# A change to a kernel

A Trainium2 kernel in raw Bass. Each change is traced through the code before it is run; then its result is given, and at the end why.

## The inputs

From the reference program:

~~~python
kernel_name = 'mk_lm_tower_d1_tok_ids1024_r4_c5c45f'
~~~

The reference program's inputs, by name, type and shape:

~~~text
x: int32 [64, 128]
L0_tok_token_table: float32 [12500, 128]
L0_tok_op_table: float32 [10, 128]
L0_tok_var_table: float32 [10, 128]
L0_tok_const_table: float32 [10, 128]
L0_tok_struct_table: float32 [10, 128]
L0_tok_special_table: float32 [12460, 128]
L0_attn_W_qkv: float32 [256, 768]
L0_attn_b_qkv: float32 [768]
L0_attn_W_proj: float32 [256, 256]
L0_attn_b_proj: float32 [256]
L0_ffn_sim_matrix: float32 [256, 16]
L0_ffn_gates: float32 [16]
L0_ffn_q_proj: float32 [16, 256, 128]
L0_ffn_k_proj: float32 [16, 256, 128]
L0_ffn_v_proj: float32 [16, 256, 128]
L0_ffn_o_proj: float32 [16, 128, 256]
~~~

## The kernel

This version passes the check below. Parts that the changes do not touch are left out, as marked.

~~~python
from contextlib import ExitStack
import concourse.bass as bass
from concourse import mybir
F32 = mybir.dt.float32
F32R = mybir.dt.float32r
I32 = mybir.dt.int32
U32 = mybir.dt.uint32
ALU = mybir.AluOpType
ACT = mybir.ActivationFunctionType
AX_X = mybir.AxisListType.X
P = 128
LN_EPS = 1e-5
NORM_EPS = 1e-12
DEN_EPS = 1e-6
MASKED = -1.0e30
P1_STEPS = ["ids_picked", "ln1_stats", "ln1_moments", "ln2_stats", "ln2_moments", "roots_eps", "roots",
            "x1_normed", "x1_turned", "x1_T", "qk_product", "v_product", "qk_negative", "qk_exp", "v_copied",
            "phi", "phi_q_turned", "kv_product", "phi_q_T", "kv_masked", "attn_sums", "attn_den", "attn_z",
            "attn", "h2", "x2_normed", "x2_energy", "x2_turned", "x2_T", "logits_product", "logits",
            "top_values", "top_indices", "is_two", "top_two", "gate_mask", "gate_negmax", "gate_exp",
            "gate_sum", "gate_rsum", "routing", "pair_weights", "rank_product", "ranks", "position",
            "position_index", "position_kept", "count"]
P2_STEPS = ["pair_turned", "pair_hi", "pair_lo", "pair_product", "pair_copied"]
DENSE_STEPS = ["dense_stats", "dense_moments", "dense_eps", "dense_root", "dense_x2", "dense_turned", "dense_hi", "dense_lo"]
P3_STEPS = ["pair_picked", "first_row", "qkv_sum", "heads_turned", "heads_T", "scores", "scores_masked",
            "scores_negmax", "probs", "probs_rsum", "o_weights", "probs_turned", "probs_T", "ao_product",
            "aoT_hi", "aoT_lo", "v_sum", "out_sum"]
class Tile:
    def __init__(self, c, j=None, turns=None):
        self.c, self.j = c, j
        self.p, self.q = c % 2, c % 4
        self.t = c if j is None else j * 4 + c
        self.half = c // 2 if j is None else j * 2 + c // 2
        self.quarter = c // 4 if j is None else j + c // 4
        self.turns, self.eighth = turns, None
        if turns is not None or j is None:
            self.eighth = c // 8 if j is None else turns + c // 8
    def shift(self, k):
        return Tile(self.c + k, self.j, self.turns)
    @property
    def exists(self):
        return self.j is not None or self.c >= 0
    def inside(self, n):
        return self.j is not None or 0 <= self.c < n
def run(eng, step, first, last, low, high, turn=4):
    for c in range(first, low):
        step(Tile(c))
    with eng.Fori(0, (high + 1 - low) // turn) as j:
        for k in range(turn):
            step(Tile(low + k, j) if turn == 4 else Tile(low + k, j * 2, j))
    for c in range(high + 1, last + 1):
        step(Tile(c))
def build(nc, x, token_table, op_table, var_table, const_table, struct_table, special_table,
          W_qkv, b_qkv, W_proj, b_proj, sim_matrix, gates, q_proj, k_proj, v_proj, o_proj, out):
    B, T = x.shape
    HALF = token_table.shape[1]
    C = 2 * HALF
    CH = C // P
    E = gates.shape[0]
    HD = q_proj.shape[2]
    Y = 3 * HD
    D = 16
    HG = P // D
    G = C // P
    KVW = P + 2
    NUMW = P + HG
    N_SMALL = sum(t.shape[0] for t in (op_table, var_table, const_table, struct_table))
    N_SPECIAL = special_table.shape[0]
    SCALE = float(HD) ** -0.5
    REGION = (B + 1) * T
    PAIR_TILES = 2 * B + E
    BIAS_ROWS = 33
    OSLOT = E // 2
    POOL_SLOTS = (0, 3, 6)
    DVE_SLOTS = [s for s in range(OSLOT) if s not in POOL_SLOTS]
    assert T == P and HD == P and C == 2 * P and E == 16 and B == 4 * E and PAIR_TILES % 8 == 0
    small = nc.dram_tensor("small_table", [N_SMALL, HALF], F32, kind="Internal").ap()
    sorted_x = nc.dram_tensor("sorted_x", [E * REGION + E * P, C], F32, kind="Internal").ap()
    sorted_y = nc.dram_tensor("sorted_y", [PAIR_TILES * P, Y], F32, kind="Internal").ap()
    h2_rows = nc.dram_tensor("h2_rows", [B, T, C], F32, kind="Internal").ap()
    with ExitStack() as ctx:
        def sb(name, shape, dt=F32):
            return ctx.enter_context(nc.sbuf_tensor(name, shape, dt))
        def sem(name):
            return ctx.enter_context(nc.semaphore(name))
        def sems(name, n):
            return [sem(f"{name}{i}") for i in range(n)]
        ident = sb("ident", [P, P])
        causal = sb("causal", [P, P])
        head_mask = sb("head_mask", [P, P])
        head_of_row = sb("head_of_row", [P, HG])
        earlier = sb("earlier", [P, P])
        ones = sb("ones", [P, P])
        ones_r = sb("ones_r", [P, P], F32R)
        earlier_r = sb("earlier_r", [P, P], F32R)
        zeros = sb("zeros", [P, C])
        minus_half = sb("minus_half", [P, E])
        eps = sb("eps", [P, 3])
        expert_no = sb("expert_no", [P, E])
        region_start = sb("region_start", [P, E])
        tile_no = sb("tile_no", [P, 2])
        tile_row = sb("tile_row", [P, 2])
        waiter = sb("waiter", [P, 8])
        bias = sb("bias", [BIAS_ROWS, 3 * C], F32R)
        gate_bias = sb("gate_bias", [P, E])
        gate_tmp = sb("gate_tmp", [P, E])
        ids_rows = sb("ids_rows", [B, T], I32)
        ids_rows_f = sb("ids_rows_f", [B, T])
        ids_f = sb("ids_f", [P, B])
        ids_low = sb("ids_low", [P, B])
        ids = sb("ids", [P, B, 2], U32)
        ids_now = [sb(f"ids_now{q}", [P, 2], U32) for q in range(4)]
        w_attn = sb("w_attn", [P, CH, 3 * C])
        raw = [sb(f"raw{p}", [P, C]) for p in range(2)]
        wq = [sb(f"wq_{n}", [P, E, CH, Y], F32R) for n in ("hi", "lo")]
        wo = [sb(f"wo_{n}", [P, E, C], F32R) for n in ("hi", "lo")]
        sim = sb("sim", [P, CH, E])
# ... lines 118 to 138 left out
        zden = sb("zden", [P, G, HG])
        attn = sb("attn", [P, C])
        squares = sb("squares", [P, C])
        logits = sb("logits", [P, E])
# ... lines 143 to 168 left out
        tiles_f = sb("tiles_f", [P, E])
        tiles_cum = sb("tiles_cum", [P, E])
        before = sb("before", [P, E])
        full = sb("full", [P, 2, 2, E])
        n_full = sb("n_full", [P, 2, 2])
        y_shift = sb("y_shift", [P, E])
        y_step = sb("y_step", [P, E])
        tab_tmp = sb("tab_tmp", [P, 4])
        tab_i = sb("tab_i", [1, 2, 2 * P], I32)
        fill_i = sb("fill_i", [1, E], I32)
        flag_f = sb("flag_f", [1, 1])
        flag_i = sb("flag_i", [1, 1], I32)
        row_x = sb("row_x", [P, 4, C])
        row_y = sb("row_y", [P, 4, Y])
        split = [[sb(f"split_{n}{q}", [P, CH, P], F32R) for n in ("hi", "lo")] for q in range(4)]
        h = [h4[:, q, :] for q in range(4)] + [row_x[:, q, :] for q in range(4)]
        x_buf = [row_x[:, q, :] for q in range(4)] + [b[:, c * C:(c + 1) * C] for b in (phi, qk_neg) for c in range(2)]
        y_buf = row_y, w_attn[:, :, :].rearrange("p c n -> p (c n)").rearrange("p (q y) -> p q y", y=Y)
        qkv = [w_attn[:, :, :].rearrange("p c n -> p (c n)")[:, q * Y:(q + 1) * Y] for q in range(4)]
        pair_now = [sb(f"pair_now{q}", [P, 2], U32) for q in range(4)]
        headsT = x1T[:, :].rearrange("p (a t) -> p a t", a=2)
        sc, pr = attn[:, 0:P], attn[:, P:2 * P]
        prT = pqT[:, 0, :]
        acc_v = [[x1, squares], [qk_e[:, 0:C], qk_e[:, C:2 * C]]]
        acc_p = [x2T, qk_neg[:, 0:C]]
        sneg = sb("sneg", [P, 1])
        psumm = sb("psumm", [P, 2])
        rwo = [sb(f"rwo{p}", [P, E]) for p in range(2)]
        o_part = [h4[:, 0:2, :], h4[:, 2:4, :],
                  phi[:, :].rearrange("p (j c) -> p j c", j=2)]
        aoT = [[w[:, 0, :] for w in split[p]] for p in range(2)]
        banks = [ctx.enter_context(nc.psum_tensor(f"bank{b}", [P, 512], F32)) for b in range(8)]
        ps_x1, ps_qk, ps_v, ps_pq, ps_kvb, ps_sumb, ps_x2, ps_gate = banks
        ps_kv = ps_kvb[:, 0:G * KVW].rearrange("p (g n) -> p g n", g=G)
        ps_sums = ps_sumb[:, 0:G * NUMW].rearrange("p (g n) -> p g n", g=G)
        ps_rank = ps_gate[:, E:3 * E]
        ps_turn, ps_y = banks[0:2], banks[2:6]
        ps_o = banks[0:4]
        ps_heads, ps_score, ps_prob, ps_ao = banks[4:8]
        done = {s: sem(s) for s in P1_STEPS + P2_STEPS + DENSE_STEPS + P3_STEPS}
        rows_gathered = sems("rows_gathered", 4)
        special_gathered = sems("special_gathered", 4)
        scattered = sems("scattered", 4)
# ... lines 212 to 251 left out
        N_CONSTS = 17
        def after(eng, step, tile):
            if tile.exists:
                eng.wait_ge(done[step] if isinstance(step, str) else step, tile.t + 1)
        def landed_half(eng, by_parity, tile, dmas=1):
            if tile.exists:
                eng.wait_ge(by_parity[tile.p], tile.half * (16 * dmas) + 16 * dmas)
        def landed_quarter(eng, by_four, tile, dmas=1):
            if tile.exists:
                eng.wait_ge(by_four[tile.q], tile.quarter * (16 * dmas) + 16 * dmas)
        def product_done(eng, tile, s):
            if tile.exists:
                eng.wait_ge(o_product, tile.t * OSLOT + s + 1)
        def scaled_done(eng, tile, s):
            if tile.exists:
                eng.wait_ge(o_scaled, tile.t * len(POOL_SLOTS) + POOL_SLOTS.index(s) + 1)
        def pooled_done(eng, tile, s):
            if tile.exists:
                eng.wait_ge(o_pooled, tile.t * (2 * len(POOL_SLOTS) - 1) + 2 * POOL_SLOTS.index(s) + 1)
        def added_done(eng, tile, s, n=1):
            if tile.exists:
                eng.wait_ge(o_added, tile.t * (2 * len(DVE_SLOTS)) + 2 * DVE_SLOTS.index(s) + 1 + n)
        def y_landed(eng, tile):
            if tile.exists:
                eng.wait_ge(y_stored[tile.c % 8 // 2], tile.eighth * 16 + 16)
        def run1(eng, step):
            run(eng, step, -7, B, 8, B - 9, turn=8)
        def run2(eng, step):
            run(eng, step, -8, PAIR_TILES, 8, PAIR_TILES - 9, turn=8)
        def run3(eng, step):
            run(eng, step, -4, B, 4, B - 5)
        def fill_regions(eng, half):
            eng.wait_ge(fill_ready, 1)
            n = E // 2
            at = nc.values_load_multi_w_load_instructions(
                fill_i[0:1, half * n:(half + 1) * n], engines=(eng.engine,), min_val=0, max_val=E * REGION - P)[1]
            for row in at:
                eng.dma_start(sorted_x[bass.ds(row, P), :], zeros[:, :]).then_inc(regions_filled, 16)
        def every_tile(eng, step):
            step(0, True)
            with eng.Fori(1, B) as t:
                step(t, False)
        def branch(eng, sorted_way, dense_way):
            eng.wait_ge(tables_ready, 1)
            flag = eng.value_load(flag_i[0:1, 0:1], min_val=0, max_val=1)
            with eng.If(flag < 1):
                sorted_way()
            with eng.Else():
                dense_way()
        def quarter_of(split_weights, tile):
            one = bass.ds(tile.quarter, 1)
            if tile.q == 3:
                return split_weights[1][:, one, :].rearrange("p e n -> p (e n)")
            return split_weights[0][:, one, :, tile.q * HD:(tile.q + 1) * HD].rearrange("p e c n -> p (e c) n")
        def like(tile, raw_buf):
            return raw_buf[:, :] if tile.q == 3 else raw_buf[:, :].rearrange("p (c n) -> p c n", c=CH)
# ... lines 308 to 325 left out
            def step1(i):
                tile = i.shift(1)
                if tile.inside(B):
                    after(sp, weights_lo, tile.shift(-2))
                    one = bass.ds(tile.quarter, 1)
                    if tile.q == 3:
                        src = o_proj[one].rearrange("e h c -> h (e c)")
                    else:
                        src = (q_proj, k_proj, v_proj)[tile.q][one].rearrange("e (c p) h -> p (e c) h", p=P)
                    sp.dma_start(like(tile, raw[tile.p]), src).then_inc(raw_loaded[tile.p], 16)
                tile = i.shift(2)
                if tile.inside(B):
                    after(sp, "h2", tile)
                    sp.dma_start(h2_rows[tile.t], h2[tile.p][:, :]).then_inc(h2_stored[tile.p], 16)
# ... lines 340 to 376 left out
                def token_tile(t, first):
                    if not first:
                        sp.wait_ge(done["dense_x2"], t)
                    sp.dma_start(row_x[:, 1, :], h2_rows[t]).then_inc(dense_loaded, 16)
                    sp.wait_ge(dense_added, t * E + E)
                    sp.dma_start(sorted_y[bass.ds(t * T, T), :], row_y[:, 0, :]).then_inc(dense_stored, 16)
# ... lines 383 to 386 left out
            def step3(i):
                tile = i.shift(1)
                if tile.inside(B):
                    added_done(sp, tile.shift(-2), DVE_SLOTS[0], 0)
                    sp.dma_start(row_x[:, tile.p, :], h2_rows[tile.t]).then_inc(h2_loaded[tile.p], 16)
                tile = i.shift(-1)
                if tile.inside(B):
                    after(sp, "out_sum", tile)
                    sp.dma_start(out[tile.t], row_x[:, 2 + tile.p, :]).then_inc(stored[tile.p], 16)
# ... lines 396 to 399 left out
        def _(pool):
            pool.memset(ident[:, :], 0.0).then_inc(ident_ready, 1)
            pool.memset(bias_raw, 0.0).then_inc(bias_cleared, 1)
            pool.wait_ge(ident_ready, 1)
            pool.affine_select(out=ident[:, :], in_=ident[:, :], compare_op=ALU.not_equal, fill=1.0, base=0,
                               pattern=[[-1, P]], channel_multiplier=1).then_inc(ident_ready, 1)
            pool.memset(causal[:, :], 0.0).then_inc(consts_base, 1)
            pool.memset(head_mask[:, :], 1.0).then_inc(consts_base, 1)
            pool.memset(head_of_row[:, :], 1.0).then_inc(consts_base, 1)
# ... lines 409 to 418 left out
            pool.iota(expert_no[:, :], pattern=[[1, E]], base=0, channel_multiplier=0,
                      allow_small_or_imprecise_dtypes=True).then_inc(consts_ready, 1)
            pool.iota(tile_no[:, :], pattern=[[P, 2]], base=0, channel_multiplier=1,
                      allow_small_or_imprecise_dtypes=True).then_inc(consts_ready, 1)
            pool.iota(tile_row[:, :], pattern=[[P * P, 2]], base=0, channel_multiplier=P,
                      allow_small_or_imprecise_dtypes=True).then_inc(consts_ready, 1)
            pool.iota(region_start[:, :], pattern=[[REGION, E]], base=0, channel_multiplier=0,
                      allow_small_or_imprecise_dtypes=True).then_inc(consts_ready, 1)
            pool.wait_ge(consts_base, 4)
            pool.affine_select(out=causal[:, :], in_=causal[:, :], compare_op=ALU.is_ge, fill=MASKED, base=0,
# ... lines 429 to 445 left out
            def take_wait():
                n = waits_taken[0] % 8
                waits_taken[0] += 1
                pool.tensor_tensor(waiter[:, n:n + 1], ones[:, 0:1], ones[:, 0:1], ALU.add)
            def offsets(index):
                return bass.IndirectOffsetOnAxis(ap=index, axis=0)
            def step1(i):
                if i.j is None and i.c == -5:
                    pool.wait_ge(setup_v, 4)
                    pool.tensor_tensor(sim_inv[:, :], sim_norm[:, :], minus_half[:, :], ALU.pow
                                       ).then_inc(setup_p, 1)
                gather, small_rows, scatter = i.shift(7), i.shift(6), i.shift(-1)
                ln1, ln2, norm = i.shift(4), i.shift(1), i
                rooted = ln1.inside(B) or ln2.inside(B) or norm.inside(B)
                if rooted:
                    if small_rows.inside(B):
                        landed_quarter(pool, special_gathered, small_rows)
                    for t, step in ((ln1, "ln1_moments"), (ln2, "ln2_moments"), (norm, "x2_energy")):
                        if t.inside(B):
                            after(pool, step, t)
                    pool.tensor_tensor(roots_eps[i.p][:, :], moments[i.p][:, :, 1], eps[:, :], ALU.add
                                       ).then_inc(done["roots_eps"], 1)
                if gather.inside(B):
                    pool.tensor_copy(ids_now[gather.q][:, :],
                                     ids[:, bass.ds(gather.t, 1), :].rearrange("p o n -> p (o n)")
                                     ).then_inc(done["ids_picked"], 1)
                    after(pool, "ids_picked", gather)
                if rooted:
                    after(pool, "roots_eps", i.shift(4))
                    pool.tensor_tensor(roots[i.p][:, :], roots_eps[i.p][:, :], minus_half[:, 0:3], ALU.pow
                                       ).then_inc(done["roots"], 1)
                elif small_rows.inside(B):
                    landed_quarter(pool, special_gathered, small_rows)
                if small_rows.inside(B):
                    pool.indirect_dma_start(out=h[small_rows.c % 8][:, HALF:C], out_offset=None, in_=small,
                                            in_offset=offsets(ids_now[small_rows.q][:, 0:1]),
                                            bounds_check=N_SMALL - 1, oob_is_err=False
                                            ).then_inc(rows_gathered[small_rows.q], 16)
                if gather.inside(B):
                    pool.indirect_dma_start(out=h[gather.c % 8][:, HALF:C], out_offset=None, in_=special_table,
                                            in_offset=offsets(ids_now[gather.q][:, 1:2]),
                                            bounds_check=N_SPECIAL - 1, oob_is_err=False
                                            ).then_inc(special_gathered[gather.q], 16)
                    pool.indirect_dma_start(out=h[gather.c % 8][:, 0:HALF], out_offset=None, in_=token_table,
                                            in_offset=offsets(ids_now[gather.q][:, 0:1])
                                            ).then_inc(rows_gathered[gather.q], 16)
                if scatter.inside(B):
                    after(pool, "position_index", scatter)
                    take_wait()
                    for n in range(2):
                        pool.indirect_dma_start(out=sorted_x, out_offset=offsets(position_u[scatter.q][:, n:n + 1]),
                                                in_=x2[scatter.q][:, :], in_offset=None
                                                ).then_inc(scattered[scatter.q], 16)
# ... lines 499 to 502 left out
            def sorted_way():
# ... lines 504 to 506 left out
                for e in range(1, E):
                    if e > 2:
                        pool.wait_ge(pairs_placed, count - 1)
                    pool.tensor_scalar(term[e % 2], rows, float(e * REGION), y_step[:, e:e + 1],
                                       ALU.is_ge, ALU.mult).then_inc(pairs_placed, 1)
                    pool.wait_ge(pairs_placed, count + 1)
                    pool.tensor_tensor(total, rows if e == 1 else total, term[e % 2], ALU.add
                                       ).then_inc(pairs_placed, 1)
                    count += 2
# ... lines 516 to 518 left out
            def dense_way():
                def token_tile(t, first):
                    pool.wait_ge(done["dense_moments"], t + 1)
                    pool.tensor_tensor(roots_eps[0][:, 0:1], moments[0][:, 0, 1:2], eps[:, 0:1], ALU.add
                                       ).then_inc(done["dense_eps"], 1)
                    pool.wait_ge(done["dense_eps"], t + 1)
                    pool.tensor_tensor(roots[0][:, 0:1], roots_eps[0][:, 0:1], minus_half[:, 0:1], ALU.pow
                                       ).then_inc(done["dense_root"], 1)
# ... lines 527 to 529 left out
                for n in range(2):
                    pool.iota(pair_at[:, :, n], pattern=[[T, B]], base=0, channel_multiplier=1,
                              allow_small_or_imprecise_dtypes=True).then_inc(pairs_placed, 1)
                pool.wait_ge(pairs_placed, 4)
            branch(pool, sorted_way, dense_way)
            pool.wait_ge(y_ready, 1)
            def add_part(tile, s):
# ... lines 537 to 539 left out
                if k == 0:
                    after(pool, "out_sum", tile.shift(-2))
                    scaled_done(pool, tile, s)
                    pool.tensor_tensor(acc[:, :], part[:, 0, :], part[:, 1, :], ALU.add).then_inc(o_pooled, 1)
                    return
                pooled_done(pool, tile, POOL_SLOTS[k - 1])
                scaled_done(pool, tile, s)
                pool.tensor_tensor(acc[:, :], part[:, 0, :], acc[:, :], ALU.add).then_inc(o_pooled, 1)
                pool.wait_ge(o_pooled, tile.t * (2 * len(POOL_SLOTS) - 1) + 2 * k)
                pool.tensor_tensor(acc[:, :], part[:, 1, :], acc[:, :], ALU.add).then_inc(o_pooled, 1)
            def step3(i):
                tile = i.shift(4)
                if tile.inside(B):
                    pool.tensor_copy(pair_now[tile.q][:, :],
                                     pair_at[:, bass.ds(tile.t, 1), :].rearrange("p o n -> p (o n)")
                                     ).then_inc(done["pair_picked"], 1)
                    after(pool, "pair_picked", tile)
                    after(pool, "qkv_sum", tile.shift(-2))
                    take_wait()
                    for n in range(2):
                        pool.indirect_dma_start(out=row_y[:, 2 * tile.p + n, :], out_offset=None, in_=sorted_y,
                                                in_offset=offsets(pair_now[tile.q][:, n:n + 1])
                                                ).then_inc(pairs_gathered[tile.p], 16)
                if i.inside(B):
                    for s in POOL_SLOTS:
                        add_part(i, s)
            run3(pool, step3)
        @block.scalar
        def _(act):
            act.wait_ge(inputs_loaded, 64)
            act.activation(gate_bias[:, :], gate_tmp[:, :], ACT.Exp, scale=-1.0).then_inc(setup_a, 1)
            act.copy(bias[:, :], bias_raw).then_inc(setup_a, 1)
            act.wait_ge(consts_ready, N_CONSTS)
            act.copy(earlier_r[:, :], earlier[:, :])
            act.copy(ones_r[:, :], ones[:, :]).then_inc(setup_a, 1)
            def step1(i):
                tile = i.shift(3)
                if tile.inside(B):
                    after(act, "qk_product", tile)
                    act.activation(qk_neg[:, :], ps_qk[:, :], ACT.Relu, scale=-1.0
                                   ).then_inc(done["qk_negative"], 1)
                    after(act, "qk_negative", tile)
                    act.activation(qk_e[:, :], qk_neg[:, :], ACT.Exp, scale=-1.0).then_inc(done["qk_exp"], 1)
                tile = i.shift(4)
                if tile.inside(B):
                    after(act, "x1_turned", tile)
                    act.copy(x1T[:, :], ps_x1[:, 0:C]).then_inc(done["x1_T"], 1)
                tile = i.shift(1)
                if tile.inside(B):
                    after(act, "x2_normed", tile)
                    act.activation(squares[:, :], x2[tile.q][:, :], ACT.Square,
                                   accum_out=moments[i.shift(1).p][:, 2, 1:2]).then_inc(done["x2_energy"], 1)
                tile = i.shift(3)
                if tile.inside(B):
                    after(act, "v_product", tile)
                    act.copy(vx[:, :, 0:P], ps_v[:, 0:C].rearrange("p (g n) -> p g n", g=G)
                             ).then_inc(done["v_copied"], 1)
                tile = i.shift(1)
                if tile.inside(B):
                    after(act, "x2_turned", tile)
                    act.copy(x2T[:, :], ps_x2[:, 0:C]).then_inc(done["x2_T"], 1)
                tile = i.shift(3)
                if tile.inside(B):
                    after(act, "phi_q_turned", tile)
                    act.copy(pqT[:, :, :].rearrange("p g t -> p (g t)"), ps_pq[:, 0:C]
                             ).then_inc(done["phi_q_T"], 1)
                tile = i
                if tile.inside(B):
                    after(act, "gate_negmax", tile)
                    act.activation(gexp[:, :], gated[:, :], ACT.Exp, bias=gneg[:, 0:1]
                                   ).then_inc(done["gate_exp"], 1)
                if i.inside(B):
                    landed_half(act, raw_loaded, i)
                    act.copy(quarter_of((wq[0], wo[0]), i), like(i, raw[i.p])).then_inc(weights_hi, 1)
            run1(act, step1)
            fill_regions(act, 1)
            def sorted_way():
                def step2(i):
                    tile = i.shift(2)
                    if tile.inside(PAIR_TILES):
                        after(act, "pair_product", tile.shift(-4))
                        after(act, "pair_turned", tile)
                        act.copy(split[tile.q][0][:, :, :].rearrange("p c t -> p (c t)"),
                                 ps_turn[tile.p][:, 0:C]).then_inc(done["pair_hi"], 1)
                    if i.inside(PAIR_TILES) and i.p:
                        y_landed(act, i.shift(-8))
                        after(act, "pair_copied", i.shift(-1))
                        after(act, "pair_product", i)
                        act.copy(y_buf[i.c % 8 // 4][:, i.q, :], ps_y[i.q][:, 0:Y]).then_inc(done["pair_copied"], 1)
                run2(act, step2)
            def dense_way():
                def token_tile(t, first):
                    act.wait_ge(done["dense_turned"], t + 1)
                    act.copy(split[0][0][:, :, :].rearrange("p c t -> p (c t)"), ps_turn[0][:, 0:C]
                             ).then_inc(done["dense_hi"], 1)
                every_tile(act, token_tile)
            branch(act, sorted_way, dense_way)
            def scale_slot(tile, s):
                k = POOL_SLOTS.index(s)
                if k == 0:
                    after(act, "o_weights", tile)
                pooled_done(act, tile.shift(-1), s)
                product_done(act, tile, s)
                part, ps = o_part[k], ps_o[s % len(ps_o)]
                for j in range(2):
                    e = 2 * s + j
                    last = act.mul(part[:, j, :], ps[:, j * C:(j + 1) * C], rwo[tile.p][:, e:e + 1])
                last.then_inc(o_scaled, 1)
            def step3(i):
                tile = i.shift(1)
                if tile.inside(B):
                    after(act, "scores_negmax", tile)
                    act.activation(pr[:, :], sc[:, :], ACT.Exp, bias=sneg[:, 0:1], accum_out=psumm[:, 0:1]
                                   ).then_inc(done["probs"], 1)
                if i.inside(B):
                    scale_slot(i, POOL_SLOTS[0])
                tile = i.shift(2)
                if tile.inside(B):
                    after(act, "heads_turned", tile)
                    act.copy(headsT[:, :, :].rearrange("p a t -> p (a t)"), ps_heads[:, 0:2 * P]
                             ).then_inc(done["heads_T"], 1)
                tile = i.shift(1)
                if tile.inside(B):
                    after(act, "probs_turned", tile)
                    act.copy(prT[:, :], ps_prob[:, 0:P]).then_inc(done["probs_T"], 1)
                    product_done(act, tile.shift(-2), OSLOT - 1)
                    after(act, "ao_product", tile)
                    act.copy(aoT[tile.p][0], ps_ao[:, 0:P]).then_inc(done["aoT_hi"], 1)
                if i.inside(B):
                    scale_slot(i, POOL_SLOTS[1])
                tile = i.shift(3)
                if tile.inside(B):
                    landed_half(act, pairs_gathered, tile, dmas=2)
                    act.mul(qkv[tile.q][:, :], row_y[:, 2 * tile.p, :],
                            pair_w[:, bass.ds(tile.t, 1), 0:1].rearrange("p o n -> p (o n)")
                            ).then_inc(done["first_row"], 1)
                if i.inside(B):
                    scale_slot(i, POOL_SLOTS[2])
            run3(act, step3)
        @block.vector
        def _(dve):
            def ln_moments(tile, n, src, mv):
                dve.bn_stats(stats[:, n - 1, :], src).then_inc(done[f"ln{n}_stats"], 1)
                after(dve, f"ln{n}_stats", tile)
# ... lines 684 to 687 left out
            dve.wait_ge(setup_own, 1)
            dve.tensor_scalar(ids_low[:, :], ids_f[:, :], float(N_SMALL), float(2 ** 22), ALU.is_lt, ALU.mult
                              ).then_inc(setup_own, 1)
            dve.wait_ge(setup_own, 2)
            dve.tensor_copy(ids[:, :, 0], ids_f[:, :])
            dve.scalar_tensor_tensor(ids[:, :, 1], ids_f[:, :], float(N_SMALL), ids_low[:, :],
                                     ALU.subtract, ALU.add).then_inc(setup_v, 1)
            dve.wait_ge(inputs_loaded, 64)
            dve.tensor_tensor(sim_sq[:, :, :], sim[:, :, :], sim[:, :, :], ALU.mult).then_inc(setup_v, 1)
            dve.wait_ge(setup_t, 2)
            dve.tensor_scalar(sim_norm[:, :], ps_qk[:, 0:E], NORM_EPS, None, ALU.add).then_inc(setup_v, 1)
            dve.wait_ge(setup_a, 2)
            last_row = slice(BIAS_ROWS - 1, BIAS_ROWS)
            dve.tensor_tensor(bias[last_row, :], bias_raw[last_row, :], bias[last_row, :].bitcast(F32),
                              ALU.subtract).then_inc(setup_v, 1)
            dve.tensor_scalar(gate_tmp[:, :], gate_bias[:, :], 1.0, None, ALU.add).then_inc(setup_own, 1)
            dve.wait_ge(setup_own, 3)
            dve.reciprocal(gate_bias[:, :], gate_tmp[:, :]).then_inc(setup_own, 1)
# ... lines 706 to 708 left out
            def carry():
                dve.tensor_copy(tab_tmp[:, 0:1], ones[:, 0:1])
            def step1(i):
                if i.j is None and i.c == -4:
                    dve.wait_ge(setup_p, 1)
                    dve.tensor_tensor(simn[:, :, :], sim[:, :, :],
                                      sim_inv[:, :].unsqueeze(1).broadcast_to([P, CH, E]), ALU.mult
                                      ).then_inc(setup_v, 1)
                x1_tile, x2_tile, attn_tile, phi_tile, ln1_tile = [i.shift(k) for k in (4, 1, 2, 3, 5)]
                last_tile = i.shift(-1)
                if last_tile.inside(B):
                    after(dve, "rank_product", last_tile)
                    dve.tensor_tensor(ranks[:, :], ps_rank[:, 0:E], next_row[:, :], ALU.add
                                      ).then_inc(done["ranks"], 1)
                    after(dve, "routing", last_tile)
                    now = routing[:, bass.ds(last_tile.t, 1), :].rearrange("p o e -> p (o e)")
                    for n, mine in enumerate((is_one, is_two)):
                        last = dve.scalar_tensor_tensor(
                            picked[:, 2 + n, :], now, 1.0, mine[:, :], ALU.mult, ALU.mult,
                            accum_out=pair_w[:, bass.ds(last_tile.t, 1), n:n + 1].rearrange("p o n -> p (o n)"))
                    last.then_inc(done["pair_weights"], 1)
                    after(dve, "ranks", last_tile)
                    dve.tensor_tensor(next_row[:, :], ps_rank[:, E:2 * E], next_row[:, :], ALU.add
                                      ).then_inc(done["count"], 1)
                    for n, mine in enumerate((is_one, is_two)):
                        last = dve.scalar_tensor_tensor(picked[:, n, :], ranks[:, :], 1.0, mine[:, :], ALU.mult,
                                                        ALU.mult, accum_out=position[:, n:n + 1])
                    last.then_inc(done["position"], 1)
                if ln1_tile.inside(B):
# ... lines 738 to 749 left out
                if x1_tile.inside(B):
                    dve.tensor_scalar(x1[:, :], h[x1_tile.c % 8], moments[i.p][:, 0, 0:1], roots[i.p][:, 0:1],
                                      ALU.subtract, ALU.mult).then_inc(done["x1_normed"], 1)
                if x2_tile.inside(B):
                    landed_quarter(dve, scattered, x2_tile.shift(-4), dmas=2)
# ... lines 755 to 759 left out
                if i.inside(B):
                    after(dve, "logits_product", i)
                    dve.scalar_tensor_tensor(logits[:, :], ps_gate[:, 0:E], roots[i.p][:, 2:3], gate_bias[:, :],
                                             ALU.mult, ALU.subtract).then_inc(done["logits"], 1)
                elif ln1_tile.inside(B):
                    carry()
# ... lines 766 to 775 left out
                if i.inside(B):
                    after(dve, "logits", i)
                    dve.tensor_scalar(gated[:, :], logits[:, :], 0.0, None, ALU.max)
                    dve.max(top[:, :], logits[:, :]).then_inc(done["top_values"], 1)
                if attn_tile.inside(B):
                    after(dve, "attn_den", attn_tile)
# ... lines 782 to 787 left out
                if attn_tile.inside(B):
                    after(dve, "attn_z", attn_tile)
                    dve.tensor_tensor(attn[:, :].rearrange("p (g h d) -> p g h d", g=G, d=D),
                                      ps_sums[:, :, 0:P].rearrange("p g (h d) -> p g h d", d=D),
                                      zden[:, :, :].unsqueeze(3).broadcast_to([P, G, HG, D]), ALU.mult
                                      ).then_inc(done["attn"], 1)
                if i.inside(B):
                    dve.max_index(top_at[:, :], top[:, :], logits[:, :]).then_inc(done["top_indices"], 1)
# ... lines 796 to 798 left out
                    after(dve, "attn", attn_tile)
# ... lines 800 to 821 left out
                if i.inside(B):
                    after(dve, "top_two", i)
                    dve.scalar_tensor_tensor(gmask[:, :], top_two[:, :].bitcast(F32), idle[:, 0:1], active[:, :],
                                             ALU.mult, ALU.max).then_inc(done["gate_mask"], 1)
                    after(dve, "gate_mask", i)
                    after(dve, "gate_exp", i)
                    dve.scalar_tensor_tensor(gsel[:, :], gexp[:, :], 1.0, gmask[:, :], ALU.mult, ALU.mult,
                                             accum_out=gsum[:, 0:1]).then_inc(done["gate_sum"], 1)
                if phi_tile.inside(B):
                    after(dve, "kv_product", phi_tile)
# ... lines 832 to 836 left out
                if i.inside(B):
# ... lines 838 to 840 left out
                    after(dve, "gate_rsum", i)
                    dve.tensor_scalar(now, gsel[:, :], gsum[:, 1:2], None, ALU.mult).then_inc(done["routing"], 1)
                if i.inside(B):
                    after(dve, weights_hi, i)
# ... lines 845 to 849 left out
            def link(ins):
                chain[0] += 1
                ins.then_inc(table_v, 1)
                dve.wait_ge(table_v, chain[0])
# ... lines 854 to 861 left out
            def over_tiles(t):
                return t[:, :].unsqueeze(1).broadcast_to([P, 2, E])
# ... lines 864 to 870 left out
            link(dve.scalar_tensor_tensor(tab[:, :, 1], n_full[:, 0, :], float(REGION), tab_tmp[:, 0:2],
                                          ALU.mult, ALU.add))
            link(dve.tensor_tensor(before[:, :], tiles_cum[:, :], tiles_f[:, :], ALU.subtract))
            link(dve.scalar_tensor_tensor(y_shift[:, :], before[:, :], float(P), region_start[:, :], ALU.mult,
                                          ALU.subtract))
            link(dve.tensor_tensor(y_step[:, 1:E], y_shift[:, 1:E], y_shift[:, 0:E - 1], ALU.subtract))
            dve.wait_ge(table_t, 1)
            link(dve.tensor_reduce(flag_f[:, :], ps_qk[0:1, 0:P], AX_X, ALU.max))
            link(dve.tensor_scalar(flag_i[:, :], flag_f[:, :], 0.0, None, ALU.is_gt))
            dve.wait_ge(table_t, 2)
# ... lines 881 to 883 left out
                def step2(i):
                    tile = i.shift(2)
                    if tile.inside(PAIR_TILES):
                        after(dve, "pair_hi", tile)
                        hi, lo = [w[:, :, :].rearrange("p c t -> p (c t)") for w in split[tile.q]]
                        dve.tensor_tensor(lo, ps_turn[tile.p][:, 0:C], hi.bitcast(F32), ALU.subtract
                                          ).then_inc(done["pair_lo"], 1)
                    if i.inside(PAIR_TILES) and not i.p:
                        y_landed(dve, i.shift(-8))
                        after(dve, "pair_copied", i.shift(-1))
                        after(dve, "pair_product", i)
                        dve.tensor_copy(y_buf[i.c % 8 // 4][:, i.q, :], ps_y[i.q][:, 0:Y]).then_inc(done["pair_copied"], 1)
                run2(dve, step2)
            def dense_way():
                def token_tile(t, first):
# ... lines 899 to 907 left out
                    dve.tensor_scalar(row_x[:, 0, :], row_x[:, 1, :], moments[0][:, 0, 0:1], roots[0][:, 0:1],
                                      ALU.subtract, ALU.mult).then_inc(done["dense_x2"], 1)
                    dve.tensor_copy(rwo[0][:, :], now)
                    dve.wait_ge(done["dense_hi"], t + 1)
# ... lines 912 to 914 left out
                    for e in range(E):
# ... lines 916 to 919 left out
                        if e == 0:
                            dve.wait_ge(done["dense_lo"], t + 1)
                            ins = dve.tensor_scalar(acc, src, rwo[0][:, 0:1], None, ALU.mult)
                        else:
                            ins = dve.scalar_tensor_tensor(acc, src, rwo[0][:, e:e + 1], acc, ALU.mult, ALU.add)
                        ins.then_inc(dense_added, 1)
                every_tile(dve, token_tile)
            branch(dve, sorted_way, dense_way)
            def add_slot(tile, s):
                k = DVE_SLOTS.index(s)
                acc = acc_v[tile.p]
                if k == 0:
                    landed_half(dve, h2_loaded, tile)
                product_done(dve, tile, s)
                for j in range(2):
                    if k:
                        added_done(dve, tile, DVE_SLOTS[k - 1], j)
                    src, weight = ps_o[s % len(ps_o)][:, j * C:(j + 1) * C], rwo[tile.p][:, 2 * s + j:2 * s + j + 1]
                    if k == 0 and j == 1:
                        ins = dve.tensor_scalar(acc[1][:, :], src, weight, None, ALU.mult)
                    else:
                        base = acc[j] if k else row_x[:, tile.p, :]
                        ins = dve.scalar_tensor_tensor(acc[j][:, :], src, weight, base[:, :], ALU.mult, ALU.add)
                    ins.then_inc(o_added, 1)
            def step3(i):
                if i.inside(B):
                    add_slot(i, DVE_SLOTS[0])
                tile = i.shift(2)
                if tile.inside(B):
                    after(dve, "probs", tile.shift(-1))
                    after(dve, "scores", tile)
                    dve.scalar_tensor_tensor(sc[:, :], ps_score[:, 0:P], SCALE, causal[:, :], ALU.mult,
                                             ALU.add).then_inc(done["scores_masked"], 1)
                tile = i.shift(1)
                if tile.inside(B):
                    after(dve, "probs", tile)
                    dve.reciprocal(psumm[:, 1:2], psumm[:, 0:1]).then_inc(done["probs_rsum"], 1)
                tile = i.shift(2)
                if tile.inside(B):
                    after(dve, "scores_masked", tile)
                    dve.tensor_reduce(sneg[:, :], sc[:, :], AX_X, ALU.max, negate=True
                                      ).then_inc(done["scores_negmax"], 1)
                tile = i.shift(1)
                if tile.inside(B):
                    after(dve, "probs_rsum", tile)
                    dve.tensor_scalar(rwo[tile.p][:, :], routing[:, bass.ds(tile.t, 1), :].rearrange(
                        "p o e -> p (o e)"), psumm[:, 1:2], None, ALU.mult).then_inc(done["o_weights"], 1)
                if i.inside(B):
                    add_slot(i, DVE_SLOTS[1])
                last = i.shift(-1)
                if last.inside(B):
                    added_done(dve, last, DVE_SLOTS[-1])
                    a, b = acc_v[last.p]
                    dve.tensor_tensor(a[:, :], a[:, :], b[:, :], ALU.add).then_inc(done["v_sum"], 1)
                tile = i.shift(1)
                if tile.inside(B):
                    after(dve, "aoT_hi", tile)
                    dve.tensor_tensor(aoT[tile.p][1], ps_ao[:, 0:P], aoT[tile.p][0].bitcast(F32), ALU.subtract
                                      ).then_inc(done["aoT_lo"], 1)
                if i.inside(B):
                    add_slot(i, DVE_SLOTS[2])
                if last.inside(B):
                    after(dve, "v_sum", last)
                    pooled_done(dve, last, POOL_SLOTS[-1])
                    landed_half(dve, stored, last.shift(-2))
                    dve.tensor_tensor(row_x[:, 2 + last.p, :], acc_v[last.p][0][:, :], acc_p[last.p][:, :], ALU.add
                                      ).then_inc(done["out_sum"], 1)
                tile = i.shift(3)
                if tile.inside(B):
                    after(dve, "first_row", tile)
                    dve.scalar_tensor_tensor(qkv[tile.q][:, :], row_y[:, 2 * tile.p + 1, :],
                                             pair_w[:, bass.ds(tile.t, 1), 1:2].rearrange("p o n -> p (o n)"),
                                             qkv[tile.q][:, :], ALU.mult, ALU.add).then_inc(done["qkv_sum"], 1)
                if i.inside(B):
                    add_slot(i, DVE_SLOTS[3])
                if i.inside(B):
                    add_slot(i, DVE_SLOTS[4])
            run3(dve, step3)
        @block.tensor
        def _(pe):
            def product(ps, left, right):
                n = len(left[0])
                for c in range(n):
                    pe.matmul(ps, left[1][c], right[0][c], start=(c == 0), stop=False)
                    pe.matmul(ps, left[0][c], right[1][c], start=False, stop=False)
                    last = pe.matmul(ps, left[0][c], right[0][c], start=False, stop=(c == n - 1))
                return last
            def turn(ps, *pieces):
                for n, piece in enumerate(pieces):
                    last = pe.transpose(ps[:, n * P:(n + 1) * P], piece, ident[:, :])
                return last
            def halves(t):
                return [t[:, c * P:(c + 1) * P] for c in range(2)]
            pe.wait_ge(ident_ready, 2)
            pe.wait_ge(setup_v, 1)
            pe.transpose(ps_x1[:, 0:B], ids_rows_f[:, :], ident[0:B, 0:B]).then_inc(setup_t, 1)
            pe.wait_ge(consts_ready, N_CONSTS)
            pe.wait_ge(setup_v, 3)
# ... lines 1018 to 1023 left out
            def step1(i):
                tile = i.shift(2)
                if tile.inside(B):
                    after(pe, "attn", tile.shift(-1))
                    after(pe, "phi_q_T", tile)
                    after(pe, "kv_masked", tile)
                    for g in range(G):
                        last = pe.matmul(ps_sums[:, g, :], pqT[:, g, :], kvm[:, g, :], start=True, stop=True)
                    last.then_inc(done["attn_sums"], 1)
                tile = i.shift(4)
# ... lines 1034 to 1064 left out
                def attn_product(ps, lo, hi, name):
                    pe.matmul(ps[:, 0:hi - lo], ones_r[0:BIAS_ROWS, :], bias[:, lo:hi], start=True, stop=False)
                    for c in range(CH):
                        last = pe.matmul(ps[:, 0:hi - lo], halves(x1T)[c], w_attn[:, c, lo:hi], start=False,
                                         stop=(c == CH - 1))
                    last.then_inc(done[name], 1)
# ... lines 1071 to 1084 left out
            run1(pe, step1)
            pe.transpose(ps_qk[0:1, 0:P], third[:, :], ident[:, :]).then_inc(table_t, 1)
            pe.wait_ge(table_v, 10)
            for n in range(2):
                for g in range(2):
                    last = pe.transpose(ps_x1[0:1, (2 * n + g) * P:(2 * n + g + 1) * P], tab[:, g, n:n + 1],
                                        ident[:, :])
            last.then_inc(table_t, 1)
            def sorted_way():
# ... lines 1094 to 1130 left out
            def bank_before(s):
                n = s - len(ps_o)
                return n % OSLOT, 0 if n >= 0 else 1
            def o_slot(tile, s):
                user, back = bank_before(s)
                (scaled_done if user in POOL_SLOTS else added_done)(pe, tile.shift(-back), user)
                if s == 0:
                    after(pe, "aoT_lo", tile)
                for j in range(2):
                    last = product(ps_o[s % len(ps_o)][:, j * C:(j + 1) * C], [[a] for a in aoT[tile.p]],
                                   [[w[:, 2 * s + j, :]] for w in wo])
                last.then_inc(o_product, 1)
            def step3(i):
                def slots(*numbers):
                    if i.inside(B):
                        for s in numbers:
                            o_slot(i, s)
                slots(0)
                tile = i.shift(2)
                if tile.inside(B):
                    after(pe, "heads_T", tile.shift(-1))
                    after(pe, "qkv_sum", tile)
                    turn(ps_heads, *halves(qkv[tile.q])).then_inc(done["heads_turned"], 1)
                tile = i.shift(1)
                if tile.inside(B):
                    after(pe, "probs_T", tile.shift(-1))
                    after(pe, "probs", tile)
                    turn(ps_prob, pr[:, :]).then_inc(done["probs_turned"], 1)
                slots(1)
                tile = i.shift(2)
                if tile.inside(B):
                    after(pe, "scores_masked", tile.shift(-1))
                    after(pe, "heads_T", tile)
                    pe.matmul(ps_score[:, 0:P], headsT[:, 0, :], headsT[:, 1, :], start=True, stop=True
                              ).then_inc(done["scores"], 1)
                slots(2)
                tile = i.shift(1)
                if tile.inside(B):
                    after(pe, "aoT_lo", tile.shift(-1))
                    after(pe, "probs_T", tile)
                    pe.matmul(ps_ao[:, 0:P], qkv[tile.q][:, 2 * HD:3 * HD], prT[:, :], start=True, stop=True
                              ).then_inc(done["ao_product"], 1)
                slots(3, 4, 5, 6, 7)
            run3(pe, step3)
_INS = ["x", "L0_tok_token_table", "L0_tok_op_table", "L0_tok_var_table", "L0_tok_const_table",
        "L0_tok_struct_table", "L0_tok_special_table", "L0_attn_W_qkv", "L0_attn_b_qkv", "L0_attn_W_proj",
        "L0_attn_b_proj", "L0_ffn_sim_matrix", "L0_ffn_gates", "L0_ffn_q_proj", "L0_ffn_k_proj",
        "L0_ffn_v_proj", "L0_ffn_o_proj"]
def kernel(**inputs):
    import numpy as _np
    import concourse.bacc as _bacc
    from concourse import mybir as _mybir
    from concourse.bass_utils import run_bass_kernel_spmd as _run
    nc = _bacc.Bacc("TRN2", target_bir_lowering=False, num_devices=1)
    arrays, args = {}, []
    for name in _INS:
        a = _np.ascontiguousarray(inputs[name])
        arrays[f"in_{name}"] = a
        args.append(nc.dram_tensor(f"in_{name}", a.shape, _mybir.dt.from_np(a.dtype), kind="ExternalInput").ap())
    b, t = inputs["x"].shape
    c = 2 * inputs["L0_tok_token_table"].shape[1]
    args.append(nc.dram_tensor("out_h", (b, t, c), _mybir.dt.float32, kind="ExternalOutput").ap())
# ... lines 1193 to 1196 left out
~~~

## The check

Each version is built for the chip and then run in the instruction-level simulator with its race detector on. The run must end, and the outputs must be finite and agree with the reference within bounds. A version can fail by a data race, a semaphore race, a deadlock, NaN or inf, wrong values, a read of memory that it has not written, or a refusal by the build. The simulator fills memory that was never written with NaN and refuses most reads of bytes that still belong to an earlier tile. The race detector takes semaphore waits and drains, with what follows from them, as order. Queue order serves between TensorE's matmuls and transposes, except in the row-tile case below; on another engine it does not order a compute instruction's write after an earlier compute instruction's read, whatever the distance. It also counts as data races, when nothing orders them, two engines on one PSUM bank and 32-partition quadrant, reads included; two matmuls from different row tiles of one tiling mode into one bank and quadrant; and two Pool instructions in which different Q7 cores both read or both write the same 16 partitions, the cores being counted from each operand's start partition. A wait on an engine's compute instruction covers its earlier compute instructions. Most reads of SBUF or PSUM bytes last written under another tensor's name are refused, padding included.

## Change 1, to the kernel above

~~~diff
--- before.py
+++ after.py
@@ -22,7 +22,7 @@
             "position_index", "position_kept", "count"]
 P2_STEPS = ["pair_turned", "pair_hi", "pair_lo", "pair_product", "pair_copied"]
 DENSE_STEPS = ["dense_stats", "dense_moments", "dense_eps", "dense_root", "dense_x2", "dense_turned", "dense_hi", "dense_lo"]
-P3_STEPS = ["pair_picked", "first_row", "qkv_sum", "heads_turned", "heads_T", "scores", "scores_masked",
+P3_STEPS = ["pair_picked", "first_row", "qkv_sum", "heads_turned", "heads_T", "scores",
             "scores_negmax", "probs", "probs_rsum", "o_weights", "probs_turned", "probs_T", "ao_product",
             "aoT_hi", "aoT_lo", "v_sum", "out_sum"]
 class Tile:
@@ -66,7 +66,7 @@
     NUMW = P + HG
     N_SMALL = sum(t.shape[0] for t in (op_table, var_table, const_table, struct_table))
     N_SPECIAL = special_table.shape[0]
-    SCALE = float(HD) ** -0.5
+    HALF_SCALE = float(HD) ** -0.25
     REGION = (B + 1) * T
     PAIR_TILES = 2 * B + E
     BIAS_ROWS = 33
@@ -93,6 +93,8 @@
         ones = sb("ones", [P, P])
         ones_r = sb("ones_r", [P, P], F32R)
         earlier_r = sb("earlier_r", [P, P], F32R)
+        ident_r = sb("ident_r", [P, P], F32R)
+        causal_r = sb("causal_r", [P, P], F32R)
         zeros = sb("zeros", [P, C])
         minus_half = sb("minus_half", [P, E])
         eps = sb("eps", [P, 3])
@@ -187,7 +189,7 @@
         qkv = [w_attn[:, :, :].rearrange("p c n -> p (c n)")[:, q * Y:(q + 1) * Y] for q in range(4)]
         pair_now = [sb(f"pair_now{q}", [P, 2], U32) for q in range(4)]
         headsT = x1T[:, :].rearrange("p (a t) -> p a t", a=2)
-        sc, pr = attn[:, 0:P], attn[:, P:2 * P]
+        pr = attn[:, P:2 * P]
         prT = pqT[:, 0, :]
         acc_v = [[x1, squares], [qk_e[:, 0:C], qk_e[:, C:2 * C]]]
         acc_p = [x2T, qk_neg[:, 0:C]]
@@ -571,6 +573,8 @@
             act.copy(bias[:, :], bias_raw).then_inc(setup_a, 1)
             act.wait_ge(consts_ready, N_CONSTS)
             act.copy(earlier_r[:, :], earlier[:, :])
+            act.copy(ident_r[:, :], ident[:, :])
+            act.copy(causal_r[:, :], causal[:, :])
             act.copy(ones_r[:, :], ones[:, :]).then_inc(setup_a, 1)
             def step1(i):
                 tile = i.shift(3)
@@ -649,15 +653,15 @@
                 tile = i.shift(1)
                 if tile.inside(B):
                     after(act, "scores_negmax", tile)
-                    act.activation(pr[:, :], sc[:, :], ACT.Exp, bias=sneg[:, 0:1], accum_out=psumm[:, 0:1]
+                    act.activation(pr[:, :], ps_score[:, 0:P], ACT.Exp, bias=sneg[:, 0:1], accum_out=psumm[:, 0:1]
                                    ).then_inc(done["probs"], 1)
                 if i.inside(B):
                     scale_slot(i, POOL_SLOTS[0])
                 tile = i.shift(2)
                 if tile.inside(B):
                     after(act, "heads_turned", tile)
-                    act.copy(headsT[:, :, :].rearrange("p a t -> p (a t)"), ps_heads[:, 0:2 * P]
-                             ).then_inc(done["heads_T"], 1)
+                    act.mul(headsT[:, :, :].rearrange("p a t -> p (a t)"), ps_heads[:, 0:2 * P], HALF_SCALE
+                            ).then_inc(done["heads_T"], 1)
                 tile = i.shift(1)
                 if tile.inside(B):
                     after(act, "probs_turned", tile)
@@ -948,17 +952,12 @@
                 if tile.inside(B):
                     after(dve, "probs", tile.shift(-1))
                     after(dve, "scores", tile)
-                    dve.scalar_tensor_tensor(sc[:, :], ps_score[:, 0:P], SCALE, causal[:, :], ALU.mult,
-                                             ALU.add).then_inc(done["scores_masked"], 1)
+                    dve.tensor_reduce(sneg[:, :], ps_score[:, 0:P], AX_X, ALU.max, negate=True
+                                      ).then_inc(done["scores_negmax"], 1)
                 tile = i.shift(1)
                 if tile.inside(B):
                     after(dve, "probs", tile)
                     dve.reciprocal(psumm[:, 1:2], psumm[:, 0:1]).then_inc(done["probs_rsum"], 1)
-                tile = i.shift(2)
-                if tile.inside(B):
-                    after(dve, "scores_masked", tile)
-                    dve.tensor_reduce(sneg[:, :], sc[:, :], AX_X, ALU.max, negate=True
-                                      ).then_inc(done["scores_negmax"], 1)
                 tile = i.shift(1)
                 if tile.inside(B):
                     after(dve, "probs_rsum", tile)
@@ -1159,9 +1158,10 @@
                 slots(1)
                 tile = i.shift(2)
                 if tile.inside(B):
-                    after(pe, "scores_masked", tile.shift(-1))
+                    after(pe, "probs", tile.shift(-1))
                     after(pe, "heads_T", tile)
-                    pe.matmul(ps_score[:, 0:P], headsT[:, 0, :], headsT[:, 1, :], start=True, stop=True
+                    pe.matmul(ps_score[:, 0:P], headsT[:, 0, :], headsT[:, 1, :], start=True, stop=False)
+                    pe.matmul(ps_score[:, 0:P], ident_r[:, :], causal_r[:, :], start=False, stop=True
                               ).then_inc(done["scores"], 1)
                 slots(2)
                 tile = i.shift(1)
~~~

### Trace

1. Hunks in order, without judgement.
- `P3_STEPS` loses `scores_masked`, so one semaphore goes.
- `SCALE` (HD^-0.5) becomes `HALF_SCALE` (HD^-0.25).
- New SBUF tensors `ident_r` and `causal_r`, [128,128] F32R.
- The name `sc` (attn[:, 0:P]) is dropped; `pr` stays at attn[:, P:2P].
- ScalarE setup gains two copies, placed before the `ones_r` copy that increments `setup_a`.
- The ScalarE `probs` step reads `ps_score` (bank 5) in place of `sc`. `heads_T` becomes a `mul` by HALF_SCALE out of bank 4.
- VectorE: the `scores_masked` instruction goes, and the `tensor_reduce` that gives `scores_negmax` moves up into its place, ahead of the reciprocal, reading bank 5.
- TensorE: `scores` waits on `probs` of the previous tile and issues two matmuls into bank 5.

2. Space: each new tensor is 128 × 4 = 512 bytes per partition, 1 KiB in all. The total cannot be formed because declarations are left out, and the growth is small.

3. Who writes `ident_r` and `causal_r` before TensorE reads them? ScalarE waits `act.wait_ge(consts_ready, N_CONSTS)`, with N_CONSTS = 17, and then copies. Pool's `ident` affine_select is issued before the later constants, so the wait on those covers it. The increment on `causal`'s affine_select is left out. For the reader, TensorE in phase 3 waits on `probs`, a much later ScalarE instruction, which covers both copies. That read is closed by `after(pe, "probs", tile)`, reached at i = -1. For tile 0 the scores matmul is at i = -2 and waits `after(pe, "heads_T", tile)`, also a later ScalarE instruction. Closed there too.

4. Are the values right? `headsT` holds q and k, each times HD^-0.25, so the product carries HD^-0.5. The second matmul gives ident.T @ causal = causal, in the same [query, key] orientation that the old add used. The products 0 × -1e30 are zeros, and -1e30 stays finite in fp32. A score plus about -1e30 gives an Exp of 0. `start=True` on the first matmul and `start=False` on the second let the mask add onto the scores, as the Trainium skill's PSUM page describes for a write that finds the bits set. An fp32 matmul and an F32R one in one group also occur in `attn_product`, with each matmul's two operands of one type. `headsT` has no other printed reader after phase 1 than the scores matmul, so the scaling reaches nothing else.

5. Is bank 5 kept to one engine at a time? Tile 0: TensorE writes at i = -2, VectorE waits `after(dve, "scores", tile)` for 1 and reads. ScalarE at i = -1 waits `scores_negmax` >= 1 and reads. TensorE's write for tile 1, at i = -1, waits `probs` >= 1, and that ScalarE read itself followed VectorE's read. In a middle trip t the same chain holds with t + 1. Tile B-1 is last and has no later write. No bank conflict here.

6. Does the new TensorE wait deadlock? At trip i it wants probs(i+1). ScalarE issues that first in trip i, and it needs negmax(i+1), which VectorE issued in trip i-1. TensorE's own `turn(ps_prob, ...)` in trip i already waited for probs(i+1). There is no cycle.

7. `sneg`: negmax(t) overwrites it after `after(dve, "probs", tile.shift(-1))`. `pr`: probs(t) overwrites it after negmax(t), hence after scores(t). TensorE issues scores(t) in trip t-2, after probs_turned(t-1), so the transpose's read has ended. Both close.

8. What else did `scores_negmax` order? Old VectorE order in trip i was masked(i+2), reciprocal(i+1), negmax(i+2). The new order is negmax(i+2), then `dve.reciprocal(psumm[:, 1:2], psumm[:, 0:1])` for i+1. ScalarE's probs(i+2) writes `accum_out=psumm[:, 0:1]`, and `psumm` has only one copy. Its direct wait, `after(act, "scores_negmax", tile)`, formerly covered the reciprocal of the previous tile. Now it does not.

9. Does another path restore the order? Take a middle trip i = 5. ScalarE runs `scale_slot(5, 6)` before probs(7) in trip 6. It waits for product 6 of tile 5. TensorE's `o_slot(5, 6)` has `bank_before(6)` = (2, 0), so it waits for `added_done` of slot 2. VectorE's `add_slot(5, 2)` comes after reciprocal(6). So probs(7) is ordered after reciprocal(6), and every trip with i inside B closes this way.

10. Now the prologue, i = -1, an unrolled trip of `run3` (first = -4, low = 4). VectorE: negmax(1) waits probs >= 1 and scores >= 2, then reciprocal(0) reads psumm[:, 0:1]. There is no add_slot, since i is outside B. ScalarE in trip -1 runs:
- probs(0);
- heads_T(1), through heads_turned(1), which waits qkv_sum(1) from VectorE trip -2;
- probs_T(0), through probs_turned(0), which waits only probs(0);
- aoT_hi(0), through ao_product(0). Its `aoT_lo` wait for tile -1 and the `product_done` for tile -2 are skipped, because those tiles do not exist;
- first_row(2), through Pool's gather, which waits qkv_sum(0) from VectorE trip -3.

None of these follows reciprocal(0). In trip 0 ScalarE's first instruction is probs(1), whose wait is scores_negmax >= 2. VectorE's negmax(1) meets that wait before its reciprocal(0).

11. So ScalarE's write of psumm[:, 0:1] for tile 1 and VectorE's read of it for tile 0 have no order. `probs_rsum` is waited only by VectorE itself. VectorE's queue order says nothing about ScalarE, and the Trainium skill's overview states that engines run in parallel with only semaphores between them. The finding is a write-after-read race.

12. Remaining place: `act.mul` from PSUM to SBUF with an immediate and `tensor_reduce` with one PSUM input are both legal. Removing `sc` leaves no printed reader of it.

13. Forecast: the mask matmul, the half scales and the bank 5 handover hold. The moved reduction leaves `psumm[:, 0:1]` unprotected between tile 0 and tile 1, and the missing edge is the same on every schedule. The detector should report a data race between VectorE's reciprocal and ScalarE's Exp accumulator. Wrong values would come second at most, as the reciprocal probably reads early enough.

Verdict before the run: it fails with a data race (chance of passing: 5 in 100).

### Result

The version failed with a data race.

~~~text
RaceCondition: Single-core race (core 0)
WRITE(psumm) without proper synchronization with prior op READ(psumm) which is DVE instruction #2626, but this WRITE is only synchronized with DVE instructions through #2625.
Prior Instruction I-5995 : DVE Reciprocal wait:S[probs]>=1 out=[dt.float32@psumm_set+1:[[2, 128], [1, 1]]] in=[dt.float32@psumm_set:[[2, 128], [1, 1]]]  update:S[probs_rsum]++1
Current Instruction I-3292 : ACT Activation wait:S[scores_negmax]>=2 out=[dt.float32@attn_set+128:[[256, 128], [1, 128]], dt.float32@psumm_set:[[2, 128], [1, 1]]] in=[dt.float32@bank5_set:[[512, 128], [1, 128]], dt.float32@sneg_set:[[1, 128], [1, 1]], 1, 0] func=ActivationFunctionType.Exp  update:S[probs]++1
~~~

## Trying a fix

Steps 8 to 11 found it. READ #2626 is `dve.reciprocal` for tile 0, waiting `probs` >= 1; the ACT WRITE for tile 1 waits `scores_negmax` >= 2, reaching only #2625, the moved reduction. That reduction must again follow the reciprocal, restoring the edge for every tile without another wait.

~~~diff
--- before.py
+++ after.py
@@ -953,10 +953,12 @@
                     after(dve, "probs", tile.shift(-1))
                     after(dve, "scores", tile)
+                tile = i.shift(1)
+                if tile.inside(B):
+                    after(dve, "probs", tile)
+                    dve.reciprocal(psumm[:, 1:2], psumm[:, 0:1]).then_inc(done["probs_rsum"], 1)
+                tile = i.shift(2)
+                if tile.inside(B):
                     dve.tensor_reduce(sneg[:, :], ps_score[:, 0:P], AX_X, ALU.max, negate=True
                                       ).then_inc(done["scores_negmax"], 1)
-                tile = i.shift(1)
-                if tile.inside(B):
-                    after(dve, "probs", tile)
-                    dve.reciprocal(psumm[:, 1:2], psumm[:, 0:1]).then_inc(done["probs_rsum"], 1)
                 tile = i.shift(1)
                 if tile.inside(B):
~~~

Each `scores_negmax` count now comes after the previous tile's reciprocal, so ScalarE cannot overwrite `psumm[:, 0:1]` early. The reduction keeps its waits on `probs` and `scores`, now placed before the reciprocal, whose own `probs` wait adds no cycle. Counts and space stay as they were. The remaining risk is a later fault hidden by the first: the mask matmul's values, or a left-out dependence on `scores_masked`. Both look unlikely. Chance of passing: 90 in 100.

The patched version passed the check.

The run confirms the order in the simulator; the patched version was not run on a chip. The patch cures the fault: the real edge from the reciprocal to ScalarE's next accumulator write is back, with no extra wait. It gives up only the reduction's place ahead of the reciprocal. The mask matmul, the half scales and the `ps_score` handover stay, and passed only together. No other printed place needs mending.

## Why change 1 failed

The deciding rule is the check's: a wait on an engine's compute instruction covers its earlier compute instructions, not later ones. Before change 1 the reciprocal stood between `scores_masked` and `scores_negmax`, so ScalarE's one wait also protected the single `psumm`. The Trainium skill's overview says that engines run in parallel and synchronize only through semaphores, so the hazard exists on a chip as well.

The trace in hindsight. Steps 8 to 10 decided it, and they hold. Step 9 found the steady trips closed: `bank_before(6)` is (2, 0), and slot 2 is `DVE_SLOTS[1]`, added after the reciprocal in trip 5. Step 10 placed the gap in the unrolled trip i = -1, where no `add_slot` runs. Step 13's remark that the reciprocal "probably reads early enough" is a guess that no run tested. Step 3 leaned on partly left-out constant setup, but named the increment as unseen. The patched version keeps the mask matmul, the half scales and the bank 5 handover, and its pass settles those doubts for the simulator only.

To carry over. When an instruction that increments a semaphore moves earlier on its queue, list the reads and writes it has moved past and check whether another engine's wait on it was their only protection. Test the unrolled prologue trips separately, since waits that close the steady loop may be skipped there.
